# A change to a kernel

A Trainium2 kernel in Tile for eight cores. Each change is traced through the code before it is run; then its result is given, and at the end why.

## The inputs

From the reference program:

~~~python
kernel_name = 'mk_conv_seq_d2_conv_nhwc64_3f072b'
~~~

The reference program's inputs, by name, type and shape, before any split over the cores:

~~~text
x: bfloat16 [2, 256, 64, 64]
L0_conv_w_theta: bfloat16 [128, 256]
L0_conv_b_theta: bfloat16 [128]
L0_conv_w_phi: bfloat16 [128, 256]
L0_conv_b_phi: bfloat16 [128]
L0_conv_w_g: bfloat16 [128, 256]
L0_conv_b_g: bfloat16 [128]
L0_conv_w_out: bfloat16 [256, 128]
L0_conv_b_out: bfloat16 [256]
L1_conv_norm1_g: bfloat16 [256]
L1_conv_norm1_b: bfloat16 [256]
L1_conv_qkv_w: bfloat16 [768, 256]
L1_conv_qkv_b: bfloat16 [768]
L1_conv_rpb_table: bfloat16 [225, 8]
L1_conv_proj_w: bfloat16 [256, 256]
L1_conv_proj_b: bfloat16 [256]
L1_conv_gaze_w: bfloat16 [9, 9, 1, 256]
L1_conv_gaze_b: bfloat16 [256]
L1_conv_norm2_g: bfloat16 [256]
L1_conv_norm2_b: bfloat16 [256]
L1_conv_fc1_w: bfloat16 [1024, 256]
L1_conv_fc1_b: bfloat16 [1024]
L1_conv_fc2_w: bfloat16 [256, 1024]
L1_conv_fc2_b: bfloat16 [256]
~~~

## The kernel

This version passes the check below.

~~~python
import numpy as np
import ml_dtypes
import concourse.bass as bass
from concourse import mybir
from concourse.kernels.custom_comms.mesh import tile_mesh_allgather_device, tile_mesh_alltoall_device
BF = mybir.dt.bfloat16
F32 = mybir.dt.float32
ALU = mybir.AluOpType
AF = mybir.ActivationFunctionType
AX = mybir.AxisListType
GROUPS = [list(range(8))]
UNIT = 904
RATE = 430
SWITCH = 107
LAG = 200
def input_shard_spec():
    return {"L1_conv_gaze_w": (None, None, None, ("core_a", "core_b", "hbm"))}
def _perm_tables():
    ident = np.eye(128, dtype=np.float32)
    J = np.zeros((128, 128), np.float32)
    for par in range(2):
        for x in range(64):
            nx, wx = divmod(x, 8)
            J[par * 64 + 63 - (wx * 8 + nx), par * 64 + x] = 1
    return np.stack([ident, J], axis=1).astype(ml_dtypes.bfloat16)
def kernel(tc, ins, outs):
    nc = tc.nc
    with nc.allow_non_contiguous_dma("layout loads"), nc.allow_low_precision("bf16 compute"):
        _Kernel(tc, ins, outs).run()
class _Kernel:
    def __init__(self, tc, ins, outs):
        self.tc, self.nc, self.ins, self.out = tc, tc.nc, ins, outs[0]
    def run(self):
        tc = self.tc
        from contextlib import ExitStack
        with ExitStack() as st:
            P = lambda **k: st.enter_context(tc.tile_pool(**k))
            self.c1 = P(name="c1", bufs=1)
            self.w2 = P(name="w2", bufs=2)
            self.w4 = P(name="w4", bufs=4)
            self.dr = P(name="dr", bufs=1, space=bass.MemoryType.DRAM)
            self.ps = P(name="ps", bufs=2, space=bass.MemoryType.PSUM)
            self.pa = P(name="pa", bufs=1, space=bass.MemoryType.PSUM)
            self.rr = 0
            self.tail = False
            self.chains = []
            self.credit = 0.0
            self.now = 0.0
            self.clk = {}
            self.banks = [0.0, 0.0]
            self.used = 0
            self.kv = [[], []]
            self.a0 = [None, None]
            self.L = [dict(b=0), dict(b=1)]
            PE, ACT, DVE = mybir.EngineType.PE, mybir.EngineType.Activation, mybir.EngineType.DVE
            self.setup_a()
            self.theta(0)
            for _ in self.proj_chunk(0):
                pass
            with tc.manual_schedule(engines={PE, ACT, DVE}):
                self.body()
    def body(self):
        parts = [(0, 0, 4), (0, 4, 2), (0, 6, 2), (1, 0, 4), (1, 4, 2), (1, 6, 2)]
        ev = {k[:2]: dict(done=False, t=0.0) for k in parts}
        pj = self.chain(self.proj_gen())
        sc = self.chain(self.setup_c(), pj)
        po = self.chain(self.proj_own(), pj)
        th = self.chain(self.theta_gen(1), po)
        s00 = self.chain(self.stage1(0, 0, 4), ev[0, 0], sc)
        sd = self.chain(self.setup_d(), sc, th)
        s04 = self.chain(self.stage1(0, 4, 2), ev[0, 4], sc)
        s06 = self.chain(self.stage1(0, 6, 2, send=0), ev[0, 6], sc, s04)
        a0 = self.chain(self.attn(0), s00, s04, s06)
        c0 = self.chain(self.conv(0), s00, s06)
        p0 = [self.chain(self.proj(0, q), a0, c0, pri=3) for q in range(2)]
        s10 = self.chain(self.stage1(1, 0, 4), ev[1, 0], s06, pri=1)
        s14 = self.chain(self.stage1(1, 4, 2, send=0), ev[1, 4], s10, pri=1)
        im = self.chain(self.start_image(), s14, c0, pri=1)
        s16 = self.chain(self.stage1(1, 6, 2, send=1), ev[1, 6], pri=0)
        m0 = [self.chain(self.mlp_h(0, q), ev[1, 6], p0[q], pri=4) for q in range(2)]
        a1 = self.chain(self.attn(1), s16, s14, *m0, pri=2)
        c1 = self.chain(self.conv(1), s16, im, pri=1)
        for q in range(2):
            self.chain(self.mlp_o(0, q), m0[q], pri=5)
        for q in range(2):
            p = self.chain(self.proj(1, q), a1, c1, pri=0)
            h = self.chain(self.mlp_h(1, q), p, pri=1)
            self.chain(self.mlp_o(1, q), h, pri=2)
        self.stream(parts, ev, {1: [pj], 3: [po, sc, th]})
        self.tail = True
        self.drain()
    def start_image(self):
        yield dict(lat=3000)
        self.image(1, 0)
        yield dict(dve=900)
    def chain(self, gen, *after, pri=0):
        c = dict(gen=gen, after=after, done=False, t=0.0, ready=0.0, last=None, pri=pri)
        self.chains.append(c)
        return c
    def able(self, c):
        return all(d["done"] for d in c["after"])
    def start_time(self, c):
        return max([c["ready"]] + [d["t"] for d in c["after"]])
    def advance(self, c, now):
        self.used = 0
        try:
            cost = c["gen"].send(c["last"])
        except StopIteration:
            c["done"] = True
            self.chains.remove(c)
            return 0
        t = now
        tb = None
        for k, v in cost.items():
            if k == "lat":
                t += v
            elif k == "until":
                pass
            elif k == "bg":
                self.clk["pool"] = max(self.clk.get("pool", 0), t) + v
            else:
                t = max(self.clk.get(k, 0), t) + v
                self.clk[k] = t
                if k != "pe" and tb is None:
                    tb = t
        for _ in range(self.used):
            self.banks.pop(0)
            self.banks.append(tb or t)
        c["t"] = c["last"] = t
        c["ready"] = cost.get("until", t + LAG)
        return cost.get("pe", 0)
    def step(self, rate):
        self.now += UNIT
        self.credit = min(self.credit + rate, 700.0)
        first = True
        while self.credit > 0:
            for c in self.chains:
                if (self.able(c) and self.start_time(c) <= self.now and self.banks[0] <= self.now + 200
                        and self.clk.get("dve", 0) <= self.now + 1200):
                    break
            else:
                return
            if first:
                self.credit -= SWITCH
            first = False
            self.credit -= self.advance(c, self.now)
    def drain(self, only=None):
        while self.chains:
            cs = [c for c in self.chains if self.able(c) and (only is None or c in only)]
            if not cs:
                break
            t = max(min(self.start_time(c) for c in cs), self.clk.get("pe", 0))
            c = min((c for c in cs if self.start_time(c) <= t), key=lambda c: c["pri"])
            self.advance(c, self.start_time(c))
    def bank(self, dtype=F32):
        n = 512 if dtype == F32 else 1024
        self.used += 1
        if not self.tail:
            return self.ps.tile([128, n], dtype, tag="ox", name="ox")
        self.rr += 1
        which = self.rr % 3
        if which == 0:
            return self.ps.tile([128, n], dtype, tag="ox", name="ox")
        if which == 1:
            return self.pa.tile([128, n], dtype, tag="acc%d" % (self.rr // 3 % 2), name="oxa")
        return self.ps.tile([128, n], dtype, tag="S", name="oxs")
    def transposes(self, blocks, evac):
        nc = self.nc
        t = self.bank(BF)
        for i, a in enumerate(blocks):
            nc.tensor.transpose(t[:, i * 128:(i + 1) * 128], a, self.ident)
        evac(t[:, :len(blocks) * 128])
    def setup_a(self):
        nc, ins, c1 = self.nc, self.ins, self.c1
        tab = nc.inline_tensor(_perm_tables(), name="permtab")
        pt = c1.tile([128, 2, 128], BF, name="permt")
        nc.scalar.dma_start(out=pt[:], in_=tab[:, :, :])
        self.ident, self.J = pt[:, 0, :], pt[:, 1, :]
        wn = {}
        for nm in ("theta", "phi", "g"):
            wn[nm] = c1.tile([128, 256], BF, name="wn_" + nm)
            nc.scalar.dma_start(out=wn[nm][:], in_=ins["L0_conv_w_" + nm][:, :])
        self.bbc = {}
        for nm in ("theta", "phi"):
            t = c1.tile([128, 128], BF, name="bbc_" + nm)
            nc.scalar.dma_start(out=t[:], in_=ins["L0_conv_b_" + nm][:].partition_broadcast(128))
            self.bbc[nm] = t
        t = c1.tile([128, 1], BF, name="bg")
        nc.scalar.dma_start(out=t[:], in_=ins["L0_conv_b_g"][:].unsqueeze(1))
        self.load_x()
        self.load_w()
        self.setup_b()
        self.mhalf = c1.tile([128, 4], F32, name="mhalf")
        nc.vector.memset(self.mhalf[:], -0.5)
        self.wT = {}
        for nm in ("theta", "phi", "g"):
            wt = c1.tile([128, 2, 128], BF, name="wt_" + nm)
            self.transposes([wn[nm][:, k * 128:(k + 1) * 128] for k in range(2)],
                            lambda p, wt=wt: nc.vector.tensor_copy(wt[:].rearrange("p a b -> p (a b)"), p))
            self.wT[nm] = wt
        self.bg = c1.tile([128, 1], F32, name="bg32")
        nc.vector.tensor_copy(self.bg[:], t[:])
    def load_x(self):
        nc = self.nc
        pid = nc.sync.partition_id()
        xs = self.ins["x"].rearrange("b (k p) h w -> b p k h w", p=128)
        xt = [self.c1.tile([128, 2, 8, 64], BF, name="xo%d" % b) for b in range(2)]
        for k in range(2):
            nc.sync.dma_start(out=xt[0][:, k], in_=xs[0][:, k, bass.ds(pid * 8, 8), :])
        self.xo = [t[:].rearrange("p k h w -> p k (h w)") for t in xt]
        self.xk = []
        xk = self.c1.tile([128, 8, 2, 512], BF, tag="big", name="xk")
        for q in range(8):
            t = xk[:, q]
            nc.sync.dma_start(out=t, in_=xs[0][:, :, q * 8:(q + 1) * 8, :].rearrange("p k h w -> p k (h w)"))
            self.xk.append(t)
        for k in range(2):
            nc.sync.dma_start(out=xt[1][:, k], in_=xs[1][:, k, bass.ds(pid * 8, 8), :])
    def theta(self, b):
        for _ in self.theta_gen(b):
            pass
    def theta_gen(self, b):
        nc = self.nc
        if b == 0:
            self.thT = []
        thT = self.c1.tile([128, 8, 128], BF, name="thT%d" % b)
        self.thT.append(thT)
        xo = self.xo[b]
        for half in range(2):
            p = self.bank()
            for h in range(4):
                for k in range(2):
                    r = half * 4 + h
                    for d in range(2):
                        nc.tensor.matmul(p[d * 64:d * 64 + 64, h * 128:(h + 1) * 128], xo[:, k, r * 64:(r + 1) * 64],
                                         self.wT["theta"][:, k, :], start=(k == 0), stop=(k == 1))
            nc.vector.tensor_tensor(thT[:, half * 4:half * 4 + 4], p[:].rearrange("p (a c) -> p a c", a=4),
                                    self.bbc["theta"][:].unsqueeze(1).to_broadcast([128, 4, 128]), ALU.add)
            yield dict(pe=430, dve=600)
    def keys_values(self, x, ph, g):
        nc = self.nc
        p = self.bank()
        for i in range(4):
            for k in range(2):
                nc.tensor.matmul(p[:, i * 128:(i + 1) * 128], x[:, k, i * 128:(i + 1) * 128],
                                 self.wT["phi"][:, k, :], start=(k == 0), stop=(k == 1))
        nc.vector.tensor_tensor(ph, p[:].rearrange("p (a c) -> p a c", a=4),
                                self.bbc["phi"][:].unsqueeze(1).to_broadcast([128, 4, 128]), ALU.add)
        yield dict(pe=430, dve=600, until=0)
        p = self.bank()
        for k in range(2):
            nc.tensor.matmul(p[:], self.wT["g"][:, k, :], x[:, k, :], start=(k == 0), stop=(k == 1))
        nc.vector.memset(g[:, :, 64:65], 1.0)
        nc.vector.tensor_scalar(g[:, :, 0:64], p[:].rearrange("p (a c) -> p a c", a=8), self.bg[:], None, ALU.add)
        yield dict(pe=430, dve=680, until=0)
    def proj_chunk(self, q):
        if q == 0:
            self.kv0 = self.c1.tile([128, 8, 1032], BF, tag="kv0", name="kv0")
        kv = self.kv0[:, q]
        ph = kv[:, 0:512].rearrange("p (a c) -> p a c", a=4)
        g = kv[:, 512:1032].rearrange("p (a c) -> p a c", a=8)
        self.kv[0].append((ph, g))
        yield from self.keys_values(self.xk[q], ph, g)
    def proj_gen(self):
        for q in range(1, 8):
            yield from self.proj_chunk(q)
    def proj_own(self):
        own = self.c1.tile([128, 1032], BF, name="kvown")
        yield from self.keys_values(self.xo[1], own[:, 0:512].rearrange("p (a c) -> p a c", a=4),
                                   own[:, 512:1032].rearrange("p (a c) -> p a c", a=8))
        ev = self.c1.tile([128, 8, 1032], BF, tag="big", name="kvall")
        tile_mesh_allgather_device(self.tc, ev[:], own[:], "R p f -> S p R f", replica_groups=GROUPS)
        for q in range(8):
            self.kv[1].append((ev[:, q, 0:512].rearrange("p (a c) -> p a c", a=4),
                               ev[:, q, 512:1032].rearrange("p (a c) -> p a c", a=8)))
    def stream(self, parts, ev, need):
        nc = self.nc
        units = [(p, u) for p in parts for u in range(32 * p[2] // 4)]
        pend = []
        acc = {}
        def av(p, u, P):
            b, r0, nr = p
            npr = 4 // nr
            if u == 0:
                acc[p] = [self.pa.tile([128, nr, 65], F32, tag="acc%d" % r, name="acc") for r in range(2)]
            for pr in range(npr):
                for j in range(2):
                    h = (u * npr + pr) * 2 + j
                    g = self.kv[b][h // 8][1]
                    for nt in range(nr):
                        for r in range(2):
                            nc.tensor.matmul(acc[p][r][:, nt, :], P[r * 64:(r + 1) * 64, j, (pr * nr + nt) * 128:(pr * nr + nt + 1) * 128],
                                             g[r * 64:(r + 1) * 64, h % 8, :], start=(h == 0 and nt == 0),
                                             stop=(h == 63 and nt == nr - 1), skip_group_check=True)
            if u == 8 * nr - 1:
                self.finish_part(p, acc.pop(p), ev[p[:2]])
        for n, (p, u) in enumerate(units):
            b, r0, nr = p
            npr = 4 // nr
            if u == 0:
                if need.get(parts.index(p)):
                    self.drain(need[parts.index(p)])
                if r0 == 0:
                    self.a0[b] = self.c1.tile([128, 8, 65], F32, name="a0_%d" % b)
                    self.L[b]["oT"] = self.c1.tile([128, 8, 64], BF, name="oT%d" % b)
            S = self.ps.tile([128, 2, 512], F32, tag="S", name="S")
            for pr in range(npr):
                for r in range(2):
                    h = (u * npr + pr) * 2 + r
                    ph = self.kv[b][h // 8][0]
                    nc.tensor.matmul(S[:, r, pr * nr * 128:(pr + 1) * nr * 128], ph[r * 64:(r + 1) * 64, (h % 8) // 2, :],
                                     self.thT[b][r * 64:(r + 1) * 64, r0:r0 + nr].rearrange("p a c -> p (a c)"), start=True, stop=True)
            P = self.w4.tile([128, 2, 512], BF, name="P")
            nc.scalar.activation(P[:].rearrange("p a c -> p (a c)"), S[:].rearrange("p a c -> p (a c)"), AF.Exp)
            pend.append((p, u, P))
            if len(pend) > 2:
                av(*pend.pop(0))
            if not any(q == 8 * o[2] - 1 for o, q, _ in pend[:2]) or n == len(units) - 1:
                self.step(RATE)
            else:
                self.now += UNIT
                self.credit += RATE
        for it in pend:
            av(*it)
    def finish_part(self, p, acc, event):
        nc = self.nc
        b, r0, nr = p
        rs = slice(r0, r0 + nr)
        a0 = self.a0[b]
        nc.vector.tensor_copy(a0[:, rs], acc[0][:])
        nc.vector.tensor_tensor(a0[:, rs], a0[:, rs], acc[1][:], ALU.add)
        rl = self.w2.tile([128, 4, 1], F32, name="rl")
        nc.vector.reciprocal(rl[:, 0:nr], a0[:, rs, 64:65])
        nc.vector.tensor_tensor(self.L[b]["oT"][:, rs, :], a0[:, rs, 0:64], rl[:, 0:nr].to_broadcast([128, nr, 64]), ALU.mult)
        event["done"] = True
        event["t"] = self.clk["dve"] = max(self.clk.get("dve", 0), self.now) + 1100
    def col(self, name, n):
        t = self.c1.tile([128, n], BF, name="cb_" + name)
        self.nc.sync.dma_start(out=t[:], in_=self.ins[name][:].rearrange("(k p) -> p k", p=128))
        return t
    def bcast(self, name, off, n):
        t = self.c1.tile([128, n], BF, name="bc_" + name)
        self.nc.sync.dma_start(out=t[:], in_=self.ins[name][off:off + n].partition_broadcast(128))
        return t
    def setup_b(self):
        nc, ins, c1 = self.nc, self.ins, self.c1
        dma = nc.sync.dma_start
        self.kbd = [c1.tile([128, 2, 8, 4, 64], BF, name="kbd%d" % b) for b in range(2)]
        self.hmask = c1.tile([128, 4], F32, name="hmask")
        nc.vector.memset(self.hmask[:], 0.0)
        for hh in range(4):
            nc.vector.memset(self.hmask[hh * 32:hh * 32 + 32, hh:hh + 1], 1.0)
        self.kbm = c1.tile([128, 2, 4], F32, name="kbm")
        self.vbd = c1.tile([128, 8, 4, 64], BF, name="vbd")
        nc.gpsimd.memset(self.vbd[:], 0.0)
        self.img = c1.tile([128, 72, 32], BF, name="img")
        nc.gpsimd.memset(self.img[:], 0.0)
        wz = c1.tile([32, 10, 128], BF, name="wz")
        nc.gpsimd.memset(wz[:], 0.0)
        gw = ins["L1_conv_gaze_w"]
        for dy in range(9):
            dma(out=wz[:, dy, 59:68], in_=gw[dy, :, 0, :].rearrange("w c -> c w"))
        wd = self.dr.tile([32, 10, 128], BF, name="wd")
        dma(out=wd[:], in_=wz[:])
        self.TW = c1.tile([128, 160, 64], BF, name="TW")
        wda = wd[:]
        for a in range(2):
            src = bass.AP(wda.tensor, wda.offset + a * 128, [[1, 64], [256, 160], [1, 64]])
            dma(out=self.TW[a * 64:(a + 1) * 64], in_=src)
        tb = c1.tile([8, 225], BF, name="tb")
        dma(out=tb[:], in_=ins["L1_conv_rpb_table"].rearrange("i h -> h i"))
        td = self.dr.tile([8, 225], BF, name="td")
        dma(out=td[:], in_=tb[:])
        bm = c1.tile([128, 8, 64], BF, name="bm")
        tda = td[:]
        te = self.dr.tile([8, 120, 8], BF, name="te")
        dma(out=te[:], in_=bass.AP(tda.tensor, tda.offset, [[1, 8], [15, 120], [1, 8]]))
        tea = te[:]
        for wp in range(2):
            for ny in range(8):
                src = bass.AP(tea.tensor, tea.offset + ny * 8, [[960, 8], [120, 8], [1, 64]])
                dma(out=bm[wp * 64 + ny * 8: wp * 64 + ny * 8 + 8], in_=src)
        self.biasT = c1.tile([128, 8, 64], BF, name="biasT")
        nc.gpsimd.tensor_copy(self.biasT[:], bm[:, :, ::-1])
    def load_w(self):
        nc, ins, c1 = self.nc, self.ins, self.c1
        dma = nc.sync.dma_start
        self.wo = c1.tile([128, 2, 128], BF, tag="hT0", name="wo_n")
        dma(out=self.wo[:], in_=ins["L0_conv_w_out"].rearrange("(k p) c -> p k c", p=128))
        self.qn = c1.tile([128, 6, 256], BF, tag="PT", name="qkv_n")
        dma(out=self.qn[:], in_=ins["L1_conv_qkv_w"].rearrange("(k p) c -> p k c", p=128))
        self.pn = c1.tile([128, 2, 256], BF, tag="x2b0", name="proj_n")
        dma(out=self.pn[:], in_=ins["L1_conv_proj_w"].rearrange("(k p) c -> p k c", p=128))
        self.f1 = c1.tile([128, 8, 256], BF, tag="x1_1", name="fc1_n")
        dma(out=self.f1[:], in_=ins["L1_conv_fc1_w"].rearrange("(k p) c -> p k c", p=128))
        self.f2 = c1.tile([128, 2, 1024], BF, tag="vs2", name="fc2_n")
        dma(out=self.f2[:], in_=ins["L1_conv_fc2_w"].rearrange("(k p) c -> p k c", p=128))
        self.bo = self.bcast("L0_conv_b_out", 0, 256)
        self.pb = c1.tile([1, 256], BF, name="pb")
        dma(out=self.pb[:], in_=ins["L1_conv_proj_b"][:].unsqueeze(0))
        self.ones = c1.tile([1, 128], BF, name="ones")
        nc.vector.memset(self.ones[:], 1.0)
        self.vb = self.bcast("L1_conv_qkv_b", 512, 256)
        self.cols = {n: self.col(n, k) for n, k in (("L1_conv_norm1_g", 2), ("L1_conv_norm1_b", 2), ("L1_conv_norm2_g", 2),
                                                    ("L1_conv_norm2_b", 2), ("L1_conv_qkv_b", 6), ("L1_conv_gaze_b", 2),
                                                    ("L1_conv_fc1_b", 8), ("L1_conv_fc2_b", 2))}
    def setup_c(self):
        nc, c1 = self.nc, self.c1
        tr = lambda n: dict(pe=54 * n, dve=60 + 65 * n)
        self.woT = c1.tile([128, 256], BF, name="woT")
        self.transposes([self.wo[:, k, :] for k in range(2)], lambda p: nc.vector.tensor_copy(self.woT[:], p))
        yield tr(2)
        self.qkvT = c1.tile([128, 2, 768], BF, name="qkvT")
        for k in range(2):
            self.transposes([self.qn[:, o, k * 128:(k + 1) * 128] for o in range(6)],
                            lambda p, k=k: nc.vector.tensor_copy(self.qkvT[:, k, :], p))
            yield tr(6)
        f = {}
        for n, t in self.cols.items():
            f[n] = c1.tile(list(t.shape), F32, name="cf_" + n)
            nc.vector.tensor_copy(f[n][:], t[:])
        self.g1, self.b1, self.g2, self.b2 = (f["L1_conv_norm%d_%s" % (i, c)] for i in (1, 2) for c in "gb")
        self.qkvb = f["L1_conv_qkv_b"]
        for ch in range(2):
            nc.vector.tensor_scalar(self.kbm[:, ch], self.hmask[:], self.qkvb[:, 2 + ch:3 + ch], None, ALU.mult)
        self.ab = c1.tile([128, 2], F32, name="ab")
        nc.vector.tensor_tensor(self.ab[:], f["L1_conv_gaze_b"][:], self.qkvb[:, 4:6], ALU.add)
        self.f1b, self.f2b = f["L1_conv_fc1_b"], f["L1_conv_fc2_b"]
        yield dict(dve=800)
    def setup_d(self):
        nc, c1 = self.nc, self.c1
        tr = lambda n: dict(pe=54 * n, dve=60 + 65 * n)
        self.projT = c1.tile([128, 2, 256], BF, name="projT")
        self.projTp = c1.tile([128, 2, 256], BF, name="projTp")
        for k in range(2):
            self.transposes([self.pn[:, o, k * 128:(k + 1) * 128] for o in range(2)],
                            lambda p, k=k: nc.vector.tensor_copy(self.projT[:, k, :], p))
            yield tr(2)
            self.transposes([self.pn[:, o, k::2] for o in range(2)],
                            lambda p, k=k: nc.vector.tensor_copy(self.projTp[:, k, :], p))
            yield tr(2)
        self.fc1T = c1.tile([128, 2, 1024], BF, name="fc1T")
        for k in range(2):
            self.transposes([self.f1[:, o, k * 128:(k + 1) * 128] for o in range(8)],
                            lambda p, k=k: nc.vector.tensor_copy(self.fc1T[:, k, :], p))
            yield tr(8)
        self.fc2T = c1.tile([128, 8, 256], BF, name="fc2T")
        for o in range(2):
            self.transposes([self.f2[:, o, k * 128:(k + 1) * 128] for k in range(8)],
                            lambda p, o=o: nc.vector.tensor_copy(self.fc2T[:, :, o * 128:(o + 1) * 128],
                                                                 p.rearrange("p (k c) -> p k c", k=8)))
            yield tr(8)
    def rstd(self, mv, n):
        nc = self.nc
        rs = self.w4.tile([128, 2], F32, name="rs")
        ve = self.w4.tile([128, 2], F32, name="ve")
        nc.vector.tensor_scalar(ve[:, 0:n], mv[:, 0:n, 1], 1e-5, None, ALU.add)
        nc.gpsimd.tensor_tensor(rs[:, 0:n], ve[:, 0:n], self.mhalf[:, 0:n], ALU.pow)
        return rs
    def ln_stats(self, xin):
        nc = self.nc
        n = xin.shape[1]
        st = self.w4.tile([128, 2, 6], F32, name="st")
        mv = self.w4.tile([128, 2, 2], F32, name="mv")
        for t in range(n):
            nc.vector.bn_stats(st[:, t, :], xin[:, t, :])
        for t in range(n):
            nc.vector.bn_aggr(mv[:, t, :], st[:, t, :])
        return mv, self.rstd(mv, n)
    def ln_apply(self, xin, mv, rs):
        nc = self.nc
        n = xin.shape[1]
        xn = self.w4.tile([128, 2, 256], BF, name="xn")
        for t in range(n):
            nc.vector.tensor_scalar(xn[:, t, :], xin[:, t, :], mv[:, t, 0:1], rs[:, t:t + 1], ALU.subtract, ALU.mult)
        return xn
    def channels_psum(self, xn, n):
        nc = self.nc
        p = self.bank(BF)
        for k in range(2):
            for t in range(n):
                nc.tensor.transpose(p[:, (k * n + t) * 128:(k * n + t + 1) * 128], xn[:, t, k * 128:(k + 1) * 128], self.ident)
        return p
    def l1_alloc(self, b):
        c1, L = self.c1, self.L[b]
        L["x1"] = c1.tile([128, 4, 256], F32, tag="x1_%d" % b, name="x1")
        L["xT"] = c1.tile([128, 2, 8, 64], BF, name="xT_%d" % b)
        L["xW"] = c1.tile([128, 2, 8, 8, 8], BF, name="xW_%d" % b)
        L["qT"] = c1.tile([128, 2, 8, 8, 8], BF, name="qT_%d" % b)
        if b == 0:
            L["vs"] = [(0, c1.tile([128, 8, 8, 32], BF, tag="vs0", name="vs"))]
        else:
            L["vs"] = [(0, c1.tile([128, 8, 6, 32], BF, tag="vs2", name="vs")),
                       (6, c1.tile([128, 8, 2, 32], BF, tag="vs1", name="vs"))]
        L["vr"] = {}
    def stage1(self, b, r0, nr, send=None):
        nc, L = self.nc, self.L[b]
        if "xT" not in L:
            self.l1_alloc(b)
        xo, oT, xT, xW, qT = self.xo[b], L["oT"][:].rearrange("p a c -> p (a c)"), L["xT"], L["xW"], L["qT"]
        t0, n = r0 // 2, nr // 2
        rows = slice(r0, r0 + nr)
        p = self.bank()
        for i in range(n):
            sl = slice((t0 + i) * 128, (t0 + i + 1) * 128)
            nc.tensor.matmul(p[:, i * 256:(i + 1) * 256], oT[:, sl], self.woT[:], start=True, stop=False, skip_group_check=True)
            for k in range(2):
                nc.tensor.matmul(p[:, i * 256 + k * 128:i * 256 + (k + 1) * 128], xo[:, k, sl], self.ident,
                                 start=False, stop=(k == 1), skip_group_check=True)
        x1 = L["x1"][:, t0:t0 + n]
        nc.vector.tensor_tensor(x1, p[:, 0:n * 256].rearrange("p (a c) -> p a c", a=n),
                                self.bo[:].unsqueeze(1).to_broadcast([128, n, 256]), ALU.add)
        mv, rs = self.ln_stats(x1)
        yield dict(pe=214 * n, dve=170 + 640 * n, pool=500)
        xn = self.ln_apply(x1, mv, rs)
        yield dict(dve=330 * n)
        p = self.channels_psum(xn, n)
        for k in range(2):
            nc.vector.tensor_scalar(xT[:, k, rows].rearrange("p r (w n) -> p r n w", w=8),
                                    p[:, k * n * 128:(k + 1) * n * 128].rearrange("p (r n w) -> p r n w", r=nr, n=8),
                                    self.g1[:, k:k + 1], self.b1[:, k:k + 1], ALU.mult, ALU.add)
        yield dict(pe=108 * n, dve=120 + 270 * n)
        for rp in range(r0, r0 + nr, 2):
            p = self.bank()
            for i in range(2):
                for k in range(2):
                    for d in range(2):
                        nc.tensor.matmul(p[d * 64:d * 64 + 64, i * 256:(i + 1) * 256], xT[:, k, rp + i, :],
                                         self.qkvT[:, k, 512:768], start=(k == 0), stop=(k == 1))
            off, vs = [v for v in L["vs"] if v[0] <= rp][-1]
            nc.vector.tensor_tensor(vs[:, :, rp - off:rp - off + 2, :].rearrange("p j r c -> p r j c"),
                                    p[:].rearrange("p (r j c) -> p r j c", r=2, j=8),
                                    self.vb[:].rearrange("p (j c) -> p j c", j=8).unsqueeze(1).to_broadcast([128, 2, 8, 32]), ALU.add)
            if rp == r0:
                for k in range(2):
                    nc.gpsimd.tensor_copy(xW[:, k, :, rows, :].rearrange("p n r w -> p r w n"),
                                          xT[:, k, rows].rearrange("p r (w n) -> p r w n", w=8))
            yield dict(pe=430, dve=600, bg=1130 * n if rp == r0 else 0, until=0)
        if send is not None:
            self.exchange_v(b, send)
        c = nr * 64
        for ch in range(2):
            p = self.bank()
            for k in range(2):
                nc.tensor.matmul(p[:, 0:c], self.qkvT[:, k, 256 + ch * 128:256 + (ch + 1) * 128], xT[:, k, rows].rearrange("p r x -> p (r x)"),
                                 start=(k == 0), stop=(k == 1))
            pv = p[:, 0:c].rearrange("p (r w n) -> p r w n", r=nr, w=8)
            kb = self.kbd[b][:, ch].rearrange("p n h (r w) -> p h r w n", r=8)
            for hh in range(4):
                if self.tail and hh % 2:
                    nc.scalar.activation(kb[:, hh, rows], pv, AF.Identity, scale=self.hmask[:, hh:hh + 1], bias=self.kbm[:, ch, hh:hh + 1])
                else:
                    nc.vector.tensor_scalar(kb[:, hh, rows], pv, self.qkvb[:, 2 + ch:3 + ch], self.hmask[:, hh:hh + 1], ALU.add, ALU.mult)
            yield dict(pe=c, dve=240 + 4 * c if not self.tail else 120 + 2 * c, until=0)
            p = self.bank()
            for k in range(2):
                nc.tensor.matmul(p[:, 0:c], self.qkvT[:, k, ch * 128:(ch + 1) * 128], xT[:, k, rows].rearrange("p r x -> p (r x)"),
                                 start=(k == 0), stop=(k == 1))
            nc.vector.tensor_scalar(qT[:, ch, :, rows, :].rearrange("p n r w -> p r w n"),
                                    p[:, 0:c].rearrange("p (r w n) -> p r w n", r=nr, w=8),
                                    self.qkvb[:, ch:ch + 1], 4.0, ALU.add, ALU.mult)
            yield dict(pe=c, dve=60 + c, until=0)
    def exchange_v(self, b, i):
        L = self.L[b]
        off, vs = L["vs"][i]
        nr = vs.shape[2]
        vr = self.c1.tile([128, 8, nr * 32], BF, tag="vr%d" % i, name="vr")
        tile_mesh_alltoall_device(self.tc, vr[:], vs[:].rearrange("p j r c -> p j (r c)"), replica_groups=GROUPS, stream="v")
        L["vr"][i] = (off, nr, vr)
    def image(self, b, i):
        nc = self.nc
        off, nr, vr = self.L[b]["vr"][i]
        v = vr[:].rearrange("p y (r c) -> p r y c", r=nr)
        f0 = 4 + off * 8
        nc.vector.tensor_copy(self.img[0:64, f0:f0 + nr * 8, :].rearrange("p (r y) c -> p r y c", r=nr), v[0:64])
        nc.vector.tensor_copy(self.img[64:128, f0 - 1:f0 - 1 + nr * 8, :].rearrange("p (r y) c -> p r y c", r=nr), v[64:128])
    def conv(self, b):
        nc, c1, L = self.nc, self.c1, self.L[b]
        gs = c1.tile([128, 8, 16, 8], BF, name="gs")
        yield dict(lat=3500)
        for i in range(len(L["vs"])):
            if not (b == 1 and i == 0):
                self.image(b, i)
        yield dict(dve=1100 if b == 0 else 300)
        for q in range(2):
            p = self.bank()
            for cp in range(8):
                for d in range(5):
                    for par in range(2):
                        c = (q * 8 + cp) * 2 + par
                        nc.tensor.matmul(p[par * 64:par * 64 + 64, cp * 64:(cp + 1) * 64], self.TW[:, c * 5 + d, :],
                                         self.img[:, 2 * d:2 * d + 64, c], start=(d == 0), stop=(d == 4), skip_group_check=True)
                if cp in (1, 3, 5):
                    yield dict(pe=540, until=0)
            nc.vector.tensor_copy(gs[:, :, q * 8:q * 8 + 8, :].rearrange("p y c r -> p c r y"),
                                  p[:].rearrange("p (c r y) -> p c r y", c=8, r=8))
            yield dict(pe=540, dve=600)
        gr = c1.tile([128, 8, 128], BF, name="gr")
        tile_mesh_alltoall_device(self.tc, gr[:], gs[:].rearrange("p y c r -> p y (c r)"), replica_groups=GROUPS, stream="g")
        yield dict(lat=3500)
        gzT = c1.tile([128, 2, 8, 64], BF, name="gzT")
        L["gzT"] = gzT
        grv = gr[:].rearrange("p j (c r) -> p r (j c)", r=8)
        p = self.bank(BF)
        for r in range(8):
            nc.tensor.transpose(p[:, r * 128:(r + 1) * 128], grv[:, r, :], self.J)
        nc.vector.tensor_copy(gzT[:].rearrange("p a r x -> p r a x"), p[:].rearrange("p (r a x) -> p r a x", r=8, a=2))
        yield dict(pe=432, dve=1100)
    def attn_v(self, b, wp):
        nc, xW = self.nc, self.L[b]["xW"]
        p = self.bank()
        for i in range(2):
            w = wp * 2 + i
            for k in range(2):
                for d in range(2):
                    nc.tensor.matmul(p[d * 64:d * 64 + 64, i * 256:(i + 1) * 256], xW[:, k, w].rearrange("p r x -> p (r x)"),
                                     self.qkvT[:, k, 512:768], start=(k == 0), stop=(k == 1))
        for par in range(2):
            s = slice(par * 64, par * 64 + 64)
            o = self.vbd[s, wp * 2:wp * 2 + 2, :, par * 32:par * 32 + 32]
            i = p[s].rearrange("p (w h a d) -> p w h a d", w=2, h=4, a=2)[:, :, :, par, :]
            if self.tail:
                nc.scalar.activation(o, i, AF.Identity)
            else:
                nc.vector.tensor_copy(o, i)
    def attn_s(self, b, wp):
        nc, qT = self.nc, self.L[b]["qT"][:].rearrange("p c n r w -> p c (n r w)")
        p = self.bank()
        nc.tensor.matmul(p[:], self.ident, self.biasT[:].rearrange("p h m -> p (h m)"), start=True, stop=False, skip_group_check=True)
        for i in range(2):
            w = wp * 2 + i
            for ch in range(2):
                nc.tensor.matmul(p[i * 64:(i + 1) * 64, ch * 256:(ch + 1) * 256], qT[:, ch, w * 64:(w + 1) * 64],
                                 self.kbd[b][:, ch, w].rearrange("p h m -> p (h m)"), start=False, stop=True, skip_group_check=True)
        p3 = p[:].rearrange("p (h m) -> p h m", h=8)
        mx = self.w4.tile([128, 8, 1], F32, name="mx")
        nc.vector.tensor_reduce(mx[:], p3, AX.X, ALU.max)
        sb = self.w2.tile([128, 8, 64], F32, name="sb")
        nc.vector.tensor_tensor(sb[:], p3, mx[:].to_broadcast([128, 8, 64]), ALU.subtract)
        return sb
    def attn_e(self, sb):
        nc = self.nc
        pe = self.w2.tile([128, 8, 64], BF, name="pe")
        self.last_exp = nc.scalar.activation(pe[:], sb[:], AF.Exp)
        return pe
    def attn_n(self, pe):
        nc = self.nc
        l = self.w4.tile([128, 8, 1], F32, name="l")
        nc.vector.tensor_reduce(l[:], pe[:], AX.X, ALU.add)
        rl = self.w4.tile([128, 8, 1], F32, name="rlw")
        nc.vector.reciprocal(rl[:], l[:])
        pn = self.w4.tile([128, 8, 64], BF, name="pn")
        nc.gpsimd.tensor_tensor(pn[:], pe[:], rl[:].to_broadcast([128, 8, 64]), ALU.mult)
        return pn
    def attn_t(self, PT, pns, wp):
        nc = self.nc
        pt = self.bank(BF)
        for j in range(2):
            for hp in range(4):
                o = j * 512 + hp * 128
                nc.tensor.transpose(pt[:, o:o + 128], pns[wp + j][:, hp * 2:hp * 2 + 2, :].rearrange("p h m -> p (h m)"), self.ident)
        o = PT[:, wp:wp + 2].rearrange("p a h n -> p (a h n)")
        if self.tail:
            nc.scalar.activation(o, pt[:], AF.Identity)
        else:
            nc.vector.tensor_copy(o, pt[:])
    def attn(self, b):
        nc, c1, L = self.nc, self.c1, self.L[b]
        PT = c1.tile([128, 4, 4, 128], BF, name="PT")
        sb, pe, pn, ts, te, tn = {}, {}, {}, {}, {}, {}
        for i in range(6):
            if i < 4:
                sb[i] = self.attn_s(b, i)
                ts[i] = yield dict(pe=430, dve=1200, until=ts.get(i - 1, 0))
            if 0 <= i - 1 < 4:
                pe[i - 1] = self.attn_e(sb[i - 1])
                te[i - 1] = yield dict(act=480, until=0)
            if i < 4:
                self.attn_v(b, i)
                yield dict(pe=430, **{"act" if self.tail else "dve": 800}, until=te.get(i - 2, 0))
            else:
                yield dict(until=te[i - 2])
            if 0 <= i - 2 < 4:
                pn[i - 2] = self.attn_n(pe[i - 2])
                tn[i - 2] = yield dict(dve=700, pool=1100, until=tn.get(1, 0) if i == 4 else ts.get(i, 0))
            if i == 4:
                self.attn_t(PT, pn, 0)
                yield dict(pe=432, **{"act" if self.tail else "dve": 1100}, until=te[3])
        yield dict(until=tn[3])
        self.attn_t(PT, pn, 2)
        yield dict(pe=432, **{"act" if self.tail else "dve": 1100})
        aT = c1.tile([128, 2, 512], BF, name="aT")
        L["aT"] = aT
        for ch in range(2):
            p = self.bank()
            for w in range(8):
                for e in range(2):
                    hp = ch * 2 + e
                    o = p[e * 64:e * 64 + 64, :].rearrange("p (y n x) -> p n y x", y=8, n=8)[:, w]
                    nc.tensor.matmul(o, self.vbd[:, w, hp, :], PT[:, w // 2, hp, (w % 2) * 64:(w % 2) * 64 + 64],
                                     start=(w == 0), stop=(w == 7), skip_group_check=True)
            if self.tail:
                nc.scalar.activation(aT[:, ch, :], p[:], AF.Identity, bias=self.ab[:, ch:ch + 1])
            else:
                nc.vector.tensor_scalar(aT[:, ch, :], p[:], self.ab[:, ch:ch + 1], None, ALU.add)
            yield dict(pe=216, **{"act" if self.tail else "dve": 600}, until=0)
        yield {}
    def proj(self, b, tp):
        nc, L = self.nc, self.L[b]
        if "hT" not in L:
            L["hT"] = self.c1.tile([128, 2, 512], BF, name="hT%d" % b)
            L["x2b"] = self.c1.tile([128, 4, 256], BF, name="x2b%d" % b)
        hT, x2b = L["hT"], L["x2b"]
        p = self.bank()
        for i in range(2):
            t = tp * 2 + i
            o = p[:, i * 256:(i + 1) * 256]
            for k in range(2):
                nc.tensor.matmul(o, L["aT"][:, k, t * 128:(t + 1) * 128], self.projT[:, k, :], start=(k == 0), stop=False)
            nc.tensor.matmul(o, self.ones[:], self.pb[:], start=False, stop=False)
            for k in range(2):
                nc.tensor.matmul(o, L["gzT"][:, k, 2 * t:2 * t + 2, :].rearrange("p r x -> p (r x)"), self.projTp[:, k, :], start=False, stop=(k == 1))
            if i == 0:
                yield dict(pe=535, until=0)
        x2 = self.w2.tile([128, 2, 256], F32, name="x2")
        nc.vector.tensor_tensor(x2[:], p[:].rearrange("p (a c) -> p a c", a=2), L["x1"][:, tp * 2:tp * 2 + 2, :], ALU.add)
        mv, rs = self.ln_stats(x2[:])
        nc.gpsimd.tensor_copy(x2b[:, tp * 2:tp * 2 + 2], x2[:])
        yield dict(pe=535, dve=1450, pool=600)
        hn = self.ln_apply(x2[:], mv, rs)
        yield dict(dve=660)
        p = self.channels_psum(hn, 2)
        for k in range(2):
            nc.vector.tensor_scalar(hT[:, k, tp * 256:(tp + 1) * 256], p[:, k * 256:(k + 1) * 256], self.g2[:, k:k + 1], self.b2[:, k:k + 1],
                                    ALU.mult, ALU.add)
        yield dict(pe=216, dve=660)
    def mlp_h(self, b, tp):
        nc, c1, L = self.nc, self.c1, self.L[b]
        sl = slice(tp * 256, (tp + 1) * 256)
        if not hasattr(self, "G"):
            self.G = c1.tile([128, 2, 2, 8, 256], BF, tag="kv0", name="G")
        G = self.G[:, b, tp]
        for o in range(0, 8, 2):
            p = self.bank()
            for e in range(2):
                for k in range(2):
                    nc.tensor.matmul(p[:, e * 256:(e + 1) * 256], self.fc1T[:, k, (o + e) * 128:(o + e + 1) * 128], L["hT"][:, k, sl],
                                     start=(k == 0), stop=(k == 1))
            for e in range(2):
                nc.scalar.activation(G[:, o + e, :], p[:, e * 256:(e + 1) * 256], AF.Gelu, bias=self.f1b[:, o + e:o + e + 1])
            yield dict(pe=430, act=720, until=0)
    def mlp_o(self, b, tp):
        nc, c1, L = self.nc, self.c1, self.L[b]
        G = self.G[:, b, tp]
        y = c1.tile([128, 2, 256], BF, tag="y%d" % tp, name="y")
        for ch in range(2):
            p = self.bank()
            for t in range(2):
                nc.tensor.matmul(p[:, t * 128:(t + 1) * 128], L["x2b"][:, tp * 2 + t, ch * 128:(ch + 1) * 128], self.ident,
                                 start=(t == 0), stop=False, skip_group_check=True)
            for o in range(8):
                nc.tensor.matmul(p[:, 0:256], self.fc2T[:, o, ch * 128:(ch + 1) * 128], G[:, o, :],
                                 start=False, stop=(o == 7), skip_group_check=True)
                if o == 3:
                    yield dict(pe=535, until=0)
            nc.vector.tensor_scalar(y[:, ch, :], p[:, 0:256], self.f2b[:, ch:ch + 1], None, ALU.add)
            yield dict(pe=430, dve=340, until=0)
        if "ev" not in L:
            L["ev"] = c1.tile([128, 2, 8, 512], BF, tag="big", name="ev")
        ev = L["ev"][:, tp]
        tile_mesh_allgather_device(self.tc, ev, y[:].rearrange("p a b -> p (a b)"), "R p f -> S p R f", replica_groups=GROUPS, stream="y")
        for ch in range(2):
            dst = self.out[b, ch * 128:(ch + 1) * 128].rearrange("c (r t h) w -> c t r (h w)", t=2, h=4)[:, tp]
            nc.sync.dma_start(out=dst, in_=ev[:, :, ch * 256:(ch + 1) * 256])
~~~

## The check

Each version is built for the chip and then run in the instruction-level simulator with its race detector on. The run must end, and the outputs must be finite and agree with the reference within bounds. A version can fail by a data race, a semaphore race, a deadlock, NaN or inf, wrong values, a read of memory that it has not written, or a refusal by the build. The simulator fills memory that was never written with NaN and refuses most reads of bytes that still belong to an earlier tile. Tile gives a tile its slot at its first write; tiles of one tag take their slots in the order in which the code first writes them, while other ready work may be reordered; a deadlock over slots is found when the kernel is built. The race detector takes semaphore waits and drains, with what follows from them, as order. Queue order serves between TensorE's matmuls and transposes, except in the row-tile case below; on another engine it does not order a compute instruction's write after an earlier compute instruction's read, whatever the distance. It also counts as data races, when nothing orders them, two engines on one PSUM bank and 32-partition quadrant, reads included; two matmuls from different row tiles of one tiling mode into one bank and quadrant; and two Pool instructions in which different Q7 cores both read or both write the same 16 partitions, the cores being counted from each operand's start partition. A wait on an engine's compute instruction covers its earlier compute instructions. Most reads of SBUF or PSUM bytes last written under another tensor's name are refused, padding included.

## Change 1, to the kernel above

~~~diff
--- before.py
+++ after.py
@@ -13,6 +13,8 @@
 RATE = 430
 SWITCH = 107
 LAG = 200
+WAIT = 4
+LO, HI = 1e-30, 1e30
 def input_shard_spec():
     return {"L1_conv_gaze_w": (None, None, None, ("core_a", "core_b", "hbm"))}
 def _perm_tables():
@@ -50,6 +52,7 @@
             self.banks = [0.0, 0.0]
             self.used = 0
             self.kv = [[], []]
+            self.kvt = [None, None]
             self.a0 = [None, None]
             self.L = [dict(b=0), dict(b=1)]
             PE, ACT, DVE = mybir.EngineType.PE, mybir.EngineType.Activation, mybir.EngineType.DVE
@@ -94,7 +97,7 @@
         self.image(1, 0)
         yield dict(dve=900)
     def chain(self, gen, *after, pri=0):
-        c = dict(gen=gen, after=after, done=False, t=0.0, ready=0.0, last=None, pri=pri)
+        c = dict(gen=gen, after=after, done=False, t=0.0, ready=0.0, last=None, pri=pri, hold=False)
         self.chains.append(c)
         return c
     def able(self, c):
@@ -114,7 +117,7 @@
         for k, v in cost.items():
             if k == "lat":
                 t += v
-            elif k == "until":
+            elif k in ("until", "hold"):
                 pass
             elif k == "bg":
                 self.clk["pool"] = max(self.clk.get("pool", 0), t) + v
@@ -123,6 +126,7 @@
                 self.clk[k] = t
                 if k != "pe" and tb is None:
                     tb = t
+        c["hold"] = cost.get("hold", False)
         for _ in range(self.used):
             self.banks.pop(0)
             self.banks.append(tb or t)
@@ -256,6 +260,7 @@
     def proj_chunk(self, q):
         if q == 0:
             self.kv0 = self.c1.tile([128, 8, 1032], BF, tag="kv0", name="kv0")
+            self.kvt[0] = self.kv0
         kv = self.kv0[:, q]
         ph = kv[:, 0:512].rearrange("p (a c) -> p a c", a=4)
         g = kv[:, 512:1032].rearrange("p (a c) -> p a c", a=8)
@@ -269,6 +274,7 @@
         yield from self.keys_values(self.xo[1], own[:, 0:512].rearrange("p (a c) -> p a c", a=4),
                                    own[:, 512:1032].rearrange("p (a c) -> p a c", a=8))
         ev = self.c1.tile([128, 8, 1032], BF, tag="big", name="kvall")
+        self.kvt[1] = ev
         tile_mesh_allgather_device(self.tc, ev[:], own[:], "R p f -> S p R f", replica_groups=GROUPS)
         for q in range(8):
             self.kv[1].append((ev[:, q, 0:512].rearrange("p (a c) -> p a c", a=4),
@@ -278,6 +284,17 @@
         units = [(p, u) for p in parts for u in range(32 * p[2] // 4)]
         pend = []
         acc = {}
+        todo = []
+        def settle(wait):
+            for it in list(todo):
+                it[0] -= 1
+                if it[0] <= 0 or not wait:
+                    todo.remove(it)
+                    for c in list(self.chains):
+                        while c["hold"] and not c["done"]:
+                            self.advance(c, self.now)
+                    self.guard(*it[1:])
+                    self.normalise(it[1], ev[it[1][:2]])
         def av(p, u, P):
             b, r0, nr = p
             npr = 4 // nr
@@ -293,7 +310,7 @@
                                              g[r * 64:(r + 1) * 64, h % 8, :], start=(h == 0 and nt == 0),
                                              stop=(h == 63 and nt == nr - 1), skip_group_check=True)
             if u == 8 * nr - 1:
-                self.finish_part(p, acc.pop(p), ev[p[:2]])
+                todo.append([WAIT, p, self.finish_part(p, acc.pop(p))])
         for n, (p, u) in enumerate(units):
             b, r0, nr = p
             npr = 4 // nr
@@ -315,6 +332,7 @@
             pend.append((p, u, P))
             if len(pend) > 2:
                 av(*pend.pop(0))
+            settle(True)
             if not any(q == 8 * o[2] - 1 for o, q, _ in pend[:2]) or n == len(units) - 1:
                 self.step(RATE)
             else:
@@ -322,16 +340,76 @@
                 self.credit += RATE
         for it in pend:
             av(*it)
-    def finish_part(self, p, acc, event):
+        settle(False)
+    def finish_part(self, p, acc):
         nc = self.nc
         b, r0, nr = p
         rs = slice(r0, r0 + nr)
         a0 = self.a0[b]
         nc.vector.tensor_copy(a0[:, rs], acc[0][:])
         nc.vector.tensor_tensor(a0[:, rs], a0[:, rs], acc[1][:], ALU.add)
+        ok = self.w2.tile([128, 2, 4], BF, name="ok")
+        nc.vector.tensor_scalar(ok[:, 0, 0:nr], a0[:, rs, 64], LO, None, ALU.is_ge)
+        nc.vector.tensor_scalar(ok[:, 1, 0:nr], a0[:, rs, 64], HI, None, ALU.is_le)
+        t = self.bank()
+        for i in range(2):
+            nc.tensor.matmul(t[0:1, 0:nr], self.onec[:], ok[:, i, 0:nr], start=(i == 0), stop=(i == 1))
+        flag = self.c1.tile([1, 1], mybir.dt.int32, name="flag%d%d" % p[:2])
+        cnt = self.w2.tile([1, 1], F32, name="cnt")
+        nc.vector.tensor_reduce(cnt[:], t[0:1, 0:nr], AX.X, ALU.add)
+        nc.vector.tensor_copy(flag[:], cnt[:])
+        return flag
+    def guard(self, p, flag):
+        tc, nc, c1 = self.tc, self.nc, self.c1
+        b, r0, nr = p
+        kv = self.kvt[b]
+        val = nc.values_load(flag[0:1, 0:1], min_val=0, max_val=256 * nr)
+        with tc.If(val < 256 * nr):
+            w = self.ps.tile([128, 512], F32, tag="ox", name="gw")
+            thr = c1.tile([128, 128], BF, tag="gthr", name="thr")
+            m = c1.tile([128, 1], F32, tag="gm", name="m")
+            mt = c1.tile([128, 1], F32, tag="gmt", name="mt")
+            mb = c1.tile([128, 1], BF, tag="gmb", name="mb")
+            mr = c1.tile([1, 128], BF, tag="gmr", name="mr")
+            s = c1.tile([128, 65], F32, tag="gs65", name="s65")
+            P = c1.tile([128, 512], BF, tag="gP", name="gP")
+            kc = c1.tile([128, 1032], BF, tag="gkc", name="kc")
+            chunk = lambda q: nc.vector.tensor_copy(kc[:], kv[:, bass.ds(q, 1), :].rearrange("p a c -> p (a c)"))
+            with tc.For_i(0, nr) as i:
+                nc.vector.tensor_copy(thr[:], self.thT[b][:, bass.ds(r0 + i, 1), :].rearrange("p a c -> p (a c)"))
+                nc.vector.memset(m[:], -3.0e38)
+                nc.vector.memset(s[:], 0.0)
+                with tc.For_i(0, 8) as q:
+                    chunk(q)
+                    for r in range(2):
+                        h = slice(r * 64, (r + 1) * 64)
+                        nc.tensor.matmul(w[:], thr[h, :], kc[h, 0:512], start=True, stop=True)
+                        nc.vector.tensor_reduce(mt[:], w[:], AX.X, ALU.max)
+                        nc.vector.tensor_tensor(m[:], m[:], mt[:], ALU.max)
+                nc.vector.tensor_scalar(mb[:], m[:], -1.0, None, ALU.mult)
+                nc.tensor.matmul(w[0:1, 0:128], mb[:], self.ident, start=True, stop=True)
+                nc.vector.tensor_copy(mr[:], w[0:1, 0:128])
+                with tc.For_i(0, 8) as q:
+                    chunk(q)
+                    for r in range(2):
+                        h = slice(r * 64, (r + 1) * 64)
+                        for a in range(4):
+                            o = w[:, a * 128:(a + 1) * 128]
+                            nc.tensor.matmul(o, kc[h, a * 128:(a + 1) * 128], thr[h, :], start=(a == 0), stop=False, skip_group_check=True)
+                            nc.tensor.matmul(o, self.ones[:], mr[:], start=False, stop=True, skip_group_check=True)
+                        nc.scalar.activation(P[:], w[:], AF.Exp)
+                        for a in range(4):
+                            g = 512 + (2 * a + r) * 65
+                            nc.tensor.matmul(w[:, 0:65], P[:, a * 128:(a + 1) * 128], kc[:, g:g + 65], start=(a == 0), stop=(a == 3))
+                        nc.vector.tensor_tensor(s[:], s[:], w[:, 0:65], ALU.add)
+                nc.vector.tensor_copy(self.a0[b][:, bass.ds(r0 + i, 1), :].rearrange("p a c -> p (a c)"), s[:])
+    def normalise(self, p, event):
+        nc = self.nc
+        b, r0, nr = p
+        rs = slice(r0, r0 + nr)
         rl = self.w2.tile([128, 4, 1], F32, name="rl")
-        nc.vector.reciprocal(rl[:, 0:nr], a0[:, rs, 64:65])
-        nc.vector.tensor_tensor(self.L[b]["oT"][:, rs, :], a0[:, rs, 0:64], rl[:, 0:nr].to_broadcast([128, nr, 64]), ALU.mult)
+        nc.vector.reciprocal(rl[:, 0:nr], self.a0[b][:, rs, 64:65])
+        nc.vector.tensor_tensor(self.L[b]["oT"][:, rs, :], self.a0[b][:, rs, 0:64], rl[:, 0:nr].to_broadcast([128, nr, 64]), ALU.mult)
         event["done"] = True
         event["t"] = self.clk["dve"] = max(self.clk.get("dve", 0), self.now) + 1100
     def col(self, name, n):
@@ -398,6 +476,8 @@
         self.bo = self.bcast("L0_conv_b_out", 0, 256)
         self.pb = c1.tile([1, 256], BF, name="pb")
         dma(out=self.pb[:], in_=ins["L1_conv_proj_b"][:].unsqueeze(0))
+        self.onec = c1.tile([128, 1], BF, name="onec")
+        nc.vector.memset(self.onec[:], 1.0)
         self.ones = c1.tile([1, 128], BF, name="ones")
         nc.vector.memset(self.ones[:], 1.0)
         self.vb = self.bcast("L1_conv_qkv_b", 512, 256)
@@ -591,7 +671,7 @@
                         nc.tensor.matmul(p[par * 64:par * 64 + 64, cp * 64:(cp + 1) * 64], self.TW[:, c * 5 + d, :],
                                          self.img[:, 2 * d:2 * d + 64, c], start=(d == 0), stop=(d == 4), skip_group_check=True)
                 if cp in (1, 3, 5):
-                    yield dict(pe=540, until=0)
+                    yield dict(pe=540, until=0, hold=True)
             nc.vector.tensor_copy(gs[:, :, q * 8:q * 8 + 8, :].rearrange("p y c r -> p c r y"),
                                   p[:].rearrange("p (c r y) -> p c r y", c=8, r=8))
             yield dict(pe=540, dve=600)
@@ -721,7 +801,7 @@
             for k in range(2):
                 nc.tensor.matmul(o, L["gzT"][:, k, 2 * t:2 * t + 2, :].rearrange("p r x -> p (r x)"), self.projTp[:, k, :], start=False, stop=(k == 1))
             if i == 0:
-                yield dict(pe=535, until=0)
+                yield dict(pe=535, until=0, hold=True)
         x2 = self.w2.tile([128, 2, 256], F32, name="x2")
         nc.vector.tensor_tensor(x2[:], p[:].rearrange("p (a c) -> p a c", a=2), L["x1"][:, tp * 2:tp * 2 + 2, :], ALU.add)
         mv, rs = self.ln_stats(x2[:])
@@ -762,7 +842,7 @@
                 nc.tensor.matmul(p[:, 0:256], self.fc2T[:, o, ch * 128:(ch + 1) * 128], G[:, o, :],
                                  start=False, stop=(o == 7), skip_group_check=True)
                 if o == 3:
-                    yield dict(pe=535, until=0)
+                    yield dict(pe=535, until=0, hold=True)
             nc.vector.tensor_scalar(y[:, ch, :], p[:, 0:256], self.f2b[:, ch:ch + 1], None, ALU.add)
             yield dict(pe=430, dve=340, until=0)
         if "ev" not in L:
~~~

### Trace

1. The diff in order:
   - Constants `WAIT`, `LO`, `HI`, the list `self.kvt`, and a chain field `hold`, which `advance` sets.
   - `proj_chunk` and `proj_own` record the tiles tagged "kv0" and "big" in `kvt`.
   - `stream` gains `todo` and `settle`. The end of `av` queues a part for four trips instead of finishing it.
   - `finish_part` adds `ok`, `cnt`, `flag` and one "ox" bank `t`.
   - `guard` adds a runtime `tc.If`, nested loops, an "ox" tile `gw` and eight SBUF tags.
   - `normalise` takes over the reciprocal and the multiply.
   - `onec` is a new [128,1] bf16 tile.
   - The yields in `conv`, `proj` and `mlp_o` that keep a bank open carry `hold=True`.

2. The count. `ok` is [128,2,4], and columns 0:nr of both planes are written from `a0[:, rs, 64]`, shape [128,nr]. The matmul has lhsT `onec` [128,1] and rhs `ok[:, i, 0:nr]`, so its output is `t[0:1, 0:nr]`. With `start` at i=0 and `stop` at i=1, a good column holds 256. For nr=4 `cnt` is 1024, for nr=2 it is 512. Both equal `256 * nr`, are exact in fp32 and lie inside `max_val`. A NaN denominator fails both compares and lowers the count.

3. First writers. `onec` gets its memset in `load_w`, which `setup_a` calls before any part. `t` is read only at [0:1, 0:nr], which the matmuls wrote. `cnt` and `flag` are single elements that are written before they are read. No padding is read.

4. Timing of `settle`. Part (0,0,4) has units 0..31; `av` for u=31 runs at trip 33. `todo` gets [4,...] and the same trip lowers it to 3; trips 34, 35 and 36 give 2, 1, 0, so `guard` and `normalise` are emitted at trip 36. The next part has 16 units, so no second part is queued by then. For the last part, `settle(False)` runs after the last `av` and before `self.tail = True`. Every event is set before `drain()`. The mid-stream drain at part 3 asks only for `po`, `sc` and `th`, none of which depends on an event.

5. Can `t = self.bank()` or `gw` find both "ox" slots held? A chain keeps an unread bank across a yield only in `conv` (cp 1,3,5), `proj` (i==0) and `mlp_o` (o==3); `stage1`, `attn`, `theta_gen` and `keys_values` evacuate before yielding. During the stream, `mlp_o` is not able, since `m0` needs ev[1,6]. `proj(0,q)` waits for `conv(0)`. A held `proj(0,0)` has ready 0 and stands before `proj(0,1)` in the list, so the second does not open first. At most one slot is held when `t` is taken, leaving the other. `t` itself is read by `tensor_reduce` at once.

6. For `gw` the hold loop runs first: `while c["hold"] and not c["done"]`. A `conv` stopped at cp 1 advances through 3 and 5 to the evacuation, whose cost has no `hold`, so the loop ends. Nothing held crosses the `If` needing a later instruction for its release.

7. PSUM total: "S" 2 slots of two banks, "ox" 2, acc0 and acc1 one each, making 8. `gw` shares "ox" and adds none.

8. SBUF total, in bytes per partition with 32-byte padding. The c1 tags come to about 177,930, the large ones being TW 20,480, "big" and "kv0" 16,512 each, kbd 16,384. w4: P 8,192, xn 4,096, pn 4,096, small ones 1,024, total 17,408. w2: x2 4,096, sb 4,096, pe 2,048, rl 64, total 10,304. Before the change this is about 205,640. New: gkc 2,080, gP 1,024, gs65 288, gthr and gmr 512, gm, gmt and gmb 96, six flags 192, ok and cnt 128, onec 32, total 4,352. The sum is about 209,990 against about 208 KiB, leaving about 3,000. Anything the collective helpers allocate in SBUF is not printed.

9. Do the tiles in `kvt` still hold keys when `guard` reads them? "kv0" is retaken by `G` in `mlp_h`, after ev[1,6]. "big" is retaken by `L["ev"]` in `mlp_o`, later still. The guard of (1,6) is emitted before `drain()`, so both reads come before the new tenants in program order.

10. The taken branch, in case a denominator leaves [1e-30, 1e30]. Pass one: `thr[h,:]` [64,128] against `kc[h,0:512]` gives [128,512], one bank. Pass two clears bits only at a=0; later blocks overwrite where the bit is clear, then `ones`×`mr` adds −m, as the Trainium skill's PSUM page gives for disjoint columns. g offset 512+(2a+r)·65 is row 2a+r; for a=3, r=1 it ends at 1032. Rounding `mb` to bf16 cancels between numerator and denominator.

11. Row tiles there: at r=1 `kc[64:128]` and the K=1 `ones` meet in one bank. Is that a pair of row tiles of one mode? K=64 and K=1 use tile heights 64 and 32, thus different modes. The r=0 and r=1 matmuls are separated by a DVE read of `w`, which the next write must await. Matmuls over K=128 are full height.

12. Engine legality: PSUM is touched only by PE, ACT and DVE. The dynamic slices are on DVE reads and writes of SBUF, within 8 rows: r0+i is at most 7. Each DVE instruction takes at most one PSUM input. `values_load` reads an int32 SBUF element after its DVE write, a dependency that is tracked. How the builder treats `tc.If` with `For_i` inside `manual_schedule` is not printed, and no line refuses it.

13. `normalise` reads `a0` after either path; both writers name the same tile, and `stage1` starts only after the event. With ordinary denominators the branch is skipped and the arithmetic equals the earlier version's.

14. No fault follows from the printed lines. The riskiest new access is the write to `gw` in an "ox" slot inside the conditional, closed by `while c["hold"] and not c["done"]`. What remains is the builder's handling of control flow and about 3,000 bytes of SBUF margin. The forecast is a pass.

Verdict before the run: it passes the check (chance of passing: 66 in 100).

### Result

The version passed the check.

## Why change 1 passed

A near version deadlocked:

~~~text
concourse.bass_interp.DeadlockException: Deadlock detected!
Tile ev_4965 (needed by I-4968, InstRemoteDMABroadcastHostgenTriggerAnt from custom_comms/mesh.py::135) is waiting for a slot of tag 'big' of pool 'c1' (bufs=1); all of that tag's slots are held by kvall_904.
Tile ox_3574 (needed by I-3515, BassTileConditionalBlock from kernel.py::363) is waiting for a slot of tag 'ox' (without tag= or offset=, a tile's tag is its name) of pool 'ps' (bufs=2); only 1 of that tag's slots is held (by ox_3414), but this control-flow block can't start until as many are free as its body uses.
[cut]
~~~

From that version to this one (the hunks that bear on the fault; 3 others are left out):

~~~diff
--- before.py
+++ after.py
@@ -127,4 +127,5 @@
                 if k != "pe" and tb is None:
                     tb = t
+        c["hold"] = cost.get("hold", False)
         for _ in range(self.used):
             self.banks.pop(0)
@@ -290,4 +291,7 @@
                 if it[0] <= 0 or not wait:
                     todo.remove(it)
+                    for c in list(self.chains):
+                        while c["hold"] and not c["done"]:
+                            self.advance(c, self.now)
                     self.guard(*it[1:])
                     self.normalise(it[1], ev[it[1][:2]])
@@ -362,18 +366,14 @@
         val = nc.values_load(flag[0:1, 0:1], min_val=0, max_val=256 * nr)
         with tc.If(val < 256 * nr):
+            w = self.ps.tile([128, 512], F32, tag="ox", name="gw")
             thr = c1.tile([128, 128], BF, tag="gthr", name="thr")
             m = c1.tile([128, 1], F32, tag="gm", name="m")
             mt = c1.tile([128, 1], F32, tag="gmt", name="mt")
+            mb = c1.tile([128, 1], BF, tag="gmb", name="mb")
+            mr = c1.tile([1, 128], BF, tag="gmr", name="mr")
             s = c1.tile([128, 65], F32, tag="gs65", name="s65")
-            P = c1.tile([128, 8, 128], BF, tag="gP", name="gP")
-            PT = c1.tile([128, 8, 128], BF, tag="gPT", name="gPT")
+            P = c1.tile([128, 512], BF, tag="gP", name="gP")
             kc = c1.tile([128, 1032], BF, tag="gkc", name="kc")
-            def scores(q):
-                nc.vector.tensor_copy(kc[:], kv[:, bass.ds(q, 1), :].rearrange("p a c -> p (a c)"))
-                S = self.ps.tile([128, 2, 512], F32, tag="S", name="S")
-                for r in range(2):
-                    nc.tensor.matmul(S[:, r, :], thr[r * 64:(r + 1) * 64, :],
-                                     kc[r * 64:(r + 1) * 64, 0:512], start=True, stop=True)
-                return S[:].rearrange("p a c -> p (a c)")
+            chunk = lambda q: nc.vector.tensor_copy(kc[:], kv[:, bass.ds(q, 1), :].rearrange("p a c -> p (a c)"))
             with tc.For_i(0, nr) as i:
                 nc.vector.tensor_copy(thr[:], self.thT[b][:, bass.ds(r0 + i, 1), :].rearrange("p a c -> p (a c)"))
@@ -381,21 +381,26 @@
                 nc.vector.memset(s[:], 0.0)
                 with tc.For_i(0, 8) as q:
-                    S = scores(q)
-                    nc.vector.tensor_reduce(mt[:], S, AX.X, ALU.max)
-                    nc.vector.tensor_tensor(m[:], m[:], mt[:], ALU.max)
-                nc.vector.tensor_scalar(m[:], m[:], -1.0, None, ALU.mult)
+                    chunk(q)
+                    for r in range(2):
+                        h = slice(r * 64, (r + 1) * 64)
+                        nc.tensor.matmul(w[:], thr[h, :], kc[h, 0:512], start=True, stop=True)
+                        nc.vector.tensor_reduce(mt[:], w[:], AX.X, ALU.max)
+                        nc.vector.tensor_tensor(m[:], m[:], mt[:], ALU.max)
+                nc.vector.tensor_scalar(mb[:], m[:], -1.0, None, ALU.mult)
+                nc.tensor.matmul(w[0:1, 0:128], mb[:], self.ident, start=True, stop=True)
+                nc.vector.tensor_copy(mr[:], w[0:1, 0:128])
                 with tc.For_i(0, 8) as q:
-                    S = scores(q)
-                    nc.scalar.activation(P[:].rearrange("p a c -> p (a c)"), S, AF.Exp, bias=m[:])
-                    t = self.ps.tile([128, 8, 128], BF, tag="ox", name="ox")
-                    for k in range(8):
-                        nc.tensor.transpose(t[:, k, :], P[:, k, :], self.ident)
-                    nc.vector.tensor_copy(PT[:], t[:])
-                    o = self.ps.tile([128, 65], F32, tag="ox", name="ox")
-                    for k in range(8):
-                        h = (k % 4) * 2 + k // 4
-                        nc.tensor.matmul(o[:], PT[:, k, :], kc[:, 512 + h * 65:577 + h * 65],
-                                         start=(k == 0), stop=(k == 7))
-                    nc.vector.tensor_tensor(s[:], s[:], o[:], ALU.add)
+                    chunk(q)
+                    for r in range(2):
+                        h = slice(r * 64, (r + 1) * 64)
+                        for a in range(4):
+                            o = w[:, a * 128:(a + 1) * 128]
+                            nc.tensor.matmul(o, kc[h, a * 128:(a + 1) * 128], thr[h, :], start=(a == 0), stop=False, skip_group_check=True)
+                            nc.tensor.matmul(o, self.ones[:], mr[:], start=False, stop=True, skip_group_check=True)
+                        nc.scalar.activation(P[:], w[:], AF.Exp)
+                        for a in range(4):
+                            g = 512 + (2 * a + r) * 65
+                            nc.tensor.matmul(w[:, 0:65], P[:, a * 128:(a + 1) * 128], kc[:, g:g + 65], start=(a == 0), stop=(a == 3))
+                        nc.vector.tensor_tensor(s[:], s[:], w[:, 0:65], ALU.add)
                 nc.vector.tensor_copy(self.a0[b][:, bass.ds(r0 + i, 1), :].rearrange("p a c -> p (a c)"), s[:])
     def normalise(self, p, event):
@@ -667,5 +672,5 @@
                                          self.img[:, 2 * d:2 * d + 64, c], start=(d == 0), stop=(d == 4), skip_group_check=True)
                 if cp in (1, 3, 5):
-                    yield dict(pe=540, until=0)
+                    yield dict(pe=540, until=0, hold=True)
             nc.vector.tensor_copy(gs[:, :, q * 8:q * 8 + 8, :].rearrange("p y c r -> p c r y"),
                                   p[:].rearrange("p (c r y) -> p c r y", c=8, r=8))
@@ -797,5 +802,5 @@
                 nc.tensor.matmul(o, L["gzT"][:, k, 2 * t:2 * t + 2, :].rearrange("p r x -> p (r x)"), self.projTp[:, k, :], start=False, stop=(k == 1))
             if i == 0:
-                yield dict(pe=535, until=0)
+                yield dict(pe=535, until=0, hold=True)
         x2 = self.w2.tile([128, 2, 256], F32, name="x2")
         nc.vector.tensor_tensor(x2[:], p[:].rearrange("p (a c) -> p a c", a=2), L["x1"][:, tp * 2:tp * 2 + 2, :], ALU.add)
~~~

The easiest place to break was the conditional in `guard`, over the two "ox" slots. The message gives the deciding rule: a control-flow block "can't start until as many are free as its body uses".

The near version's body allocated two "ox" tiles, `t` and `o`, and that tag has bufs=2, so both slots had to be free. One was held by ox_3414. That is likely a bank which `conv` or `proj` keeps across a yield; the message does not name its owner. If so, the rest of that accumulation and its evacuation stood after the block in the manually scheduled order, and block and bank waited on each other. The line about ev_4965 and kvall_904 is likely a consequence, since later work stood behind the block.

Two edits prevent this. The body now has one "ox" tile, `w`, named gw, used for every matmul. Before `self.guard(*it[1:])`, the loop `while c["hold"] and not c["done"]` advances any chain yielded with `hold=True` until its bank has been evacuated. By the quoted rule a single free slot would satisfy the new body, and the loop frees both. Each edit alone was not run. The repair arm itself is likely skipped with ordinary denominators, so the pass does not show its arithmetic.

On a chip. No chip run of this version is shown, and a pass in the simulator leaves that open.

The trace in hindsight. Step 6, with step 5, decided it: the hold loop closes the open bank before the conditional, and at most one chain holds one. Step 7 adds that gw takes no further bank. The rule that a block needs all of its body's slots before it starts was not stated, but step 6's last sentence covers it for "ox".

"Nothing held crosses the `If`" in step 6 is too wide as written. At trip 36 the next part's two open `acc` tiles and two pending `P` tiles cross the block and are released by later matmuls and copies; this is harmless because the body uses no slot of their tags.

The result settles step 12's doubt whether the builder accepts the control flow, and step 8's SBUF margin of about 3,000 bytes with the unprinted helper allocations. Step 11 rests on an assumed tile height of 32 for K=1. If the arm was skipped, the run settles neither that nor step 10's numerics.

To carry over. When a runtime conditional is inserted into a manually ordered stream, count the slots its whole body needs of each tag, and check that no accumulation left open before it holds one whose release is written after it.
